# Narrower destination windows for the edge one-hots, and re-based semaphore counting in the full-width recount loop

A Trainium2 kernel in raw Bass, reviewed for correctness before it was run.

## The reference

~~~python
import numpy as np
import jax
import jax.numpy as jnp
def _softmax(x, axis=-1):
    return jax.nn.softmax(x, axis=axis)
def _gelu(x):
    return jax.nn.gelu(x, approximate=True)
def _silu(x):
    return jax.nn.silu(x)
def _sigmoid(x):
    return jax.nn.sigmoid(x)
def _layernorm(x, axis=-1, eps=1e-05):
    m = jnp.mean(x, axis=axis, keepdims=True)
    v = jnp.var(x, axis=axis, keepdims=True)
    return (x - m) / jnp.sqrt(v + eps)
def _scatter_add(tgt, idx, src, axis=0):
    return tgt.at[idx].add(src)
def _segment_sum(src, seg, n):
    return jax.ops.segment_sum(src, seg, n)
kernel_name = 'mk_gnn_preln_d1_gnn_r32_3ea862'
def setup_inputs(seed: int=0):
    np.random.seed(seed)
    _w = jnp.asarray
    def _rec_inputs():
        import jax
        import jax.numpy as jnp
        _gk = jax.random.key(seed)
        x = -0.0002928 + 1 * jax.random.normal(jax.random.fold_in(_gk, 1), (512, 256), jnp.float32)
        _s = jax.random.randint(jax.random.fold_in(_gk, 2), (8192,), 0, 512, jnp.int32)
        _d = jax.random.randint(jax.random.fold_in(_gk, 3), (8192,), 0, 512, jnp.int32)
        _loop = jnp.arange(512, dtype=jnp.int32)
        src = jnp.concatenate([_s, _d, _loop])
        dst = jnp.concatenate([_d, _s, _loop])
        _o = jnp.argsort(dst, stable=True)
        src = src[_o]
        dst = dst[_o]
        return (x, src, dst)
    x, src, dst = _rec_inputs()
    def _L0_gnn_setup():
        import jax, jax.numpy as jnp
        import numpy as np
        N_NODES = 512
        N_EDGES = 8192
        D_IN = 256
        D_OUT = 256
        key = jax.random.key(seed)
        k1, k2, k3, k4 = jax.random.split(key, 4)
        x = jax.random.normal(k1, (N_NODES, D_IN), dtype=jnp.float32)
        edge_index = jax.random.randint(k2, (2, N_EDGES), 0, N_NODES, dtype=jnp.int64)
        limit = float(np.sqrt(6.0 / (D_IN + D_OUT)))
        W = jax.random.uniform(k3, (D_OUT, D_IN), minval=-limit, maxval=limit, dtype=jnp.float32)
        B = jax.random.normal(k4, (D_OUT, D_IN), dtype=jnp.float32) * 0.02
        return {'x': x, 'edge_index': edge_index, 'W': W, 'B': B}
    _L0_gnn_all = _L0_gnn_setup()
    _L0_gnn_in = {k: v for k, v in _L0_gnn_all.items() if k in ('W', 'B')}
    del _L0_gnn_all
    return {'x': x, 'src': src, 'dst': dst, 'L0_gnn_W': _L0_gnn_in['W'], 'L0_gnn_B': _L0_gnn_in['B']}
def reference(x, src, dst, L0_gnn_W, L0_gnn_B):
    import jax
    import jax.numpy as jnp
    def _L0_gnn_ref(x, edge_index, W, B):
        import jax, jax.numpy as jnp
        import numpy as np
        N_NODES = 512
        N_EDGES = 8192
        D_IN = 256
        D_OUT = 256
        N = x.shape[0]
        src = edge_index[0]
        dst = edge_index[1]
        A = jnp.zeros((N, N), dtype=x.dtype).at[dst, src].set(1.0)
        deg = jnp.bincount(dst, length=N).astype(x.dtype)
        inv_deg = 1.0 / jnp.where(deg == 0, 1.0, deg)
        propagated = inv_deg[:, None] * (A @ x)
        return propagated @ W.T + x @ B.T
    edge_index = jnp.stack([src, dst])
    h = jnp.maximum(_layernorm(x, axis=-1), 0.0)
    x = x + _L0_gnn_ref(h, edge_index, L0_gnn_W, L0_gnn_B)
    return x
_drawn_inputs = setup_inputs
def setup_inputs(seed=0):
    import zlib
    import numpy as np
    out = dict(_drawn_inputs(seed))
    spreads = {}
    factors = {}
    for name, (base, spread) in spreads.items():
        noise = np.random.default_rng([zlib.crc32(name.encode()), seed]).standard_normal(out[name].shape)
        drawn = base * np.exp(spread * noise) if base else spread * noise
        out[name] = jnp.asarray(drawn.astype(out[name].dtype))
    for name, factor in factors.items():
        out[name] = (out[name] * factor).astype(out[name].dtype)
    return out
~~~

## The kernel before

This version passed the check below.

~~~python
import concourse.bass as bass
import concourse.mybir as mybir
P = 128
N = 512
D = 256
E = 16896
KB = N // P
T = E // P
FC = D // P
WIN = 24
LO = WIN * KB
COLS = P * KB
EPS = 1e-5
CHUNKS = [3, 6, 9] + [12] * 9 + [6]
STARTS = [sum(CHUNKS[:c]) for c in range(len(CHUNKS) + 1)]
def window_base(t):
    return min(max(round((P * t + P / 2) * N / E - WIN / 2), 0), N - WIN)
def chunk_of(t):
    return max(c for c in range(len(CHUNKS)) if STARTS[c] <= t)
LAST_TILE = [max(t for t in range(T) if window_base(t) < P * (k + 1)) for k in range(KB)]
def build(nc, edges, x, wb, out):
    fp32, bf16, i32, i16 = mybir.dt.float32, mybir.dt.bfloat16, mybir.dt.int32, mybir.dt.int16
    ALU, ACT, AX = mybir.AluOpType, mybir.ActivationFunctionType, mybir.AxisListType
    sb = lambda name, shape, dt: nc.alloc_sbuf_tensor(name, shape, dt)
    pb = lambda name: nc.alloc_psum_tensor(name, [P, COLS], fp32)
    sem = lambda name: nc.alloc_semaphore(name)
    zeros = sb("zeros", [P, COLS], bf16)
    ones = sb("ones", [P, P], fp32)
    ident = sb("ident", [P, P], fp32)
    iota = sb("iota", [P, P], i16)
    iota_all = sb("iota_all", [P, KB * COLS], i16)
    base_i = sb("base_i", [P, T], i32)
    base = sb("base", [P, T], fp32)
    half = sb("half", [P, KB], fp32)
    ed = sb("ed", [P, 2, T], i32)
    hi = sb("hi", [P, T], i32)
    lo = sb("lo", [P, T], i32)
    hi2 = sb("hi2", [P, T, 2], i16)
    rel2 = sb("rel2", [P, T, 2], i16)
    key = sb("key", [P, T], fp32)
    off = sb("off", [P, T], fp32)
    outside = sb("outside", [P, T], fp32)
    n_out = sb("n_out", [P, 1], fp32)
    bad = sb("bad", [1, 1], i32)
    hi_hot = sb("hi_hot", [P, T, P], bf16)
    lo_hot = sb("lo_hot", [P, T, LO], bf16)
    lo_full = sb("lo_full", [P, KB * COLS], bf16)
    xs = sb("xs", [P, KB, D], fp32)
    xz = sb("xz", [P, KB, D], fp32)
    wbs = sb("wbs", [P, FC, 2 * D], fp32)
    scratch = sb("scratch", [P, 2 * KB, D], bf16)
    xsum = sb("xsum", [P, KB], fp32)
    nmean = sb("nmean", [P, KB], fp32)
    vsum = sb("vsum", [P, KB], fp32)
    var = sb("var", [P, KB], fp32)
    rstd = sb("rstd", [P, KB], fp32)
    g = sb("g", [P, KB, D], fp32)
    gT = sb("gT", [P, FC, N], fp32)
    y = sb("y", [P, KB, D], fp32)
    zs = sb("zs", [P, KB, D], fp32)
    cnt = sb("cnt", [P, KB, COLS], fp32)
    adj = sb("adj", [P, KB, P, KB], fp32)
    pairs = sb("pairs", [P, KB, P, 2], fp32)
    dsum = sb("dsum", [P, KB, P], fp32)
    degc = sb("degc", [P, KB], fp32)
    inv = sb("inv", [P, KB], fp32)
    res = sb("res", [P, KB, D], fp32)
    bank = [pb(f"bank{k}") for k in range(KB)]
    py = [pb(f"py{j}") for j in range(2)]
    pz = [pb(f"pz{j}") for j in range(2)]
    s_x, s_e, s_w = sem("x_loaded"), sem("edges_loaded"), sem("weights_loaded")
    s_zero, s_iota, s_ident, s_basei, s_half = (sem(n) for n in (
        "zeros_ready", "iota_ready", "ident_ready", "base_iota", "half_ready"))
    s_prep, s_hi, s_lo = sem("dve_prep"), sem("hi_ready"), sem("lo_ready")
    s_sum, s_mean, s_g, s_sq, s_var, s_rstd = (sem(n) for n in (
        "xsum_ready", "mean_ready", "g_ready", "square_ready", "var_ready", "rstd_ready"))
    s_gt, s_gtc, s_y, s_yc, s_z, s_zc, s_xz = (sem(n) for n in (
        "gT_in_psum", "gT_ready", "y_in_psum", "y_ready", "z_in_psum", "z_ready", "xz_ready"))
    s_counts, s_cnt, s_adj, s_dsum, s_prod, s_deg, s_inv, s_res, s_out = (sem(n) for n in (
        "counts_in_psum", "counts_ready", "adj_ready", "degree_sums", "product_in_psum",
        "degrees_clamped", "inv_ready", "result_ready", "out_written"))
    s_pair = sem("degree_pairs")
    s_bp, s_bad, s_full, s_used, s_iall = (sem(n) for n in (
        "bad_in_psum", "bad_ready", "full_window_ready", "full_window_used", "iota_all_ready"))
    xv = x.rearrange("(k p) f -> p k f", p=P)
    ov = out.rearrange("(k p) f -> p k f", p=P)
    wv = wb.rearrange("(c p) f -> p c f", p=P)
    with nc.Block() as block:
        @block.sync
        def _(sp):
            sp.dma_start(ed[:, :, :], edges).then_inc(s_e, 16)
            sp.dma_start(wbs[:, :, :], wv).then_inc(s_w, 16)
            def store(k, rnd):
                sp.wait_ge(s_res, rnd * KB + k + 1)
                sp.dma_start(ov[:, k, :], res[:, k, :]).then_inc(s_out, 16)
            for k in range(KB):
                store(k, 0)
            sp.wait_ge(s_out, 16 * KB)
            sp.wait_ge(s_bad, 1)
            with sp.If(sp.value_load(bad[0:1, 0:1], min_val=0, max_val=E) > 0):
                for k in range(KB):
                    store(k, 1)
                sp.wait_ge(s_out, 32 * KB)
        @block.gpsimd
        def _(pool):
            pool.memset(zeros[:, :], 0.0).then_inc(s_zero, 1)
            pool.iota(base_i[:, :], [[P, T]], base=P // 2, channel_multiplier=0).then_inc(s_basei, 1)
            pool.iota(iota[:, :], [[1, P]], base=0, channel_multiplier=0,
                      allow_small_or_imprecise_dtypes=True).then_inc(s_iota, 1)
            pool.memset(ones[:, :], 1.0).then_inc(s_ident, 1)
            pool.memset(half[:, :], -0.5).then_inc(s_half, 1)
            pool.wait_ge(s_ident, 1)
            pool.affine_select(ident[:, :], ones[:, :], [[-1, P]], ALU.is_equal, 0.0, base=0,
                               channel_multiplier=1).then_inc(s_ident, 1)
            pool.wait_ge(s_sum, 1)
            pool.tensor_scalar(nmean[:, :], xsum[:, :], -1.0 / D, None, ALU.mult).then_inc(s_mean, 1)
            pool.wait_ge(s_sq, 1)
            pool.tensor_scalar(var[:, :], vsum[:, :], 1.0 / D, EPS, ALU.mult, ALU.add).then_inc(s_var, 1)
            pool.wait_ge(s_var, 1)
            pool.wait_ge(s_half, 1)
            pool.tensor_tensor(rstd[:, :], var[:, :], half[:, :], ALU.pow).then_inc(s_rstd, 1)
            def residual(k):
                pool.wait_ge(s_zc, k + 1)
                pool.tensor_tensor(xz[:, k, :], xs[:, k, :], zs[:, k, :], ALU.add).then_inc(s_xz, 1)
            def degree_sum(k, rnd):
                pool.wait_ge(s_cnt, rnd * KB + k + 1)
                if rnd:
                    pool.wait_ge(s_prod, KB)
                c = cnt[:, k, :].rearrange("p (d r) -> p d r", r=KB)
                pool.tensor_tensor(pairs[:, k, :, :], c[:, :, 0:2], c[:, :, 2:4], ALU.add).then_inc(s_pair, 1)
                pool.wait_ge(s_pair, rnd * KB + k + 1)
                pool.tensor_tensor(dsum[:, k, :], pairs[:, k, :, 0], pairs[:, k, :, 1],
                                   ALU.add).then_inc(s_dsum, 1)
            pool.wait_ge(s_x, 16)
            degree_sum(0, 0)
            for k in range(KB):
                residual(k)
            for k in range(1, KB):
                degree_sum(k, 0)
            pool.wait_ge(s_bad, 1)
            with pool.If(pool.value_load(bad[0:1, 0:1], min_val=0, max_val=E) > 0):
                pool.iota(iota_all[:, :], [[1, KB * COLS]], base=0, channel_multiplier=0,
                          allow_small_or_imprecise_dtypes=True).then_inc(s_iall, 1)
                for k in range(KB):
                    degree_sum(k, 1)
        @block.scalar
        def _(act):
            act.dma_start(xs[:, :, :], xv).then_inc(s_x, 16)
            act.wait_ge(s_x, 16)
            for k in range(KB):
                a = act.activation(scratch[:, k, :], xs[:, k, :], ACT.Copy, accum_out=xsum[:, k:k + 1])
            a.then_inc(s_sum, 1)
            act.wait_ge(s_mean, 1)
            for k in range(KB):
                act.activation(g[:, k, :], xs[:, k, :], ACT.Relu,
                               bias=nmean[:, k:k + 1]).then_inc(s_g, 1)
            for k in range(KB):
                a = act.activation(scratch[:, KB + k, :], xs[:, k, :], ACT.Square, bias=nmean[:, k:k + 1],
                                   accum_out=vsum[:, k:k + 1])
            a.then_inc(s_sq, 1)
            for j in range(FC):
                act.wait_ge(s_gt, j + 1)
                act.activation(gT[:, j, :], py[j][:, :], ACT.Copy).then_inc(s_gtc, 1)
            act.wait_ge(s_rstd, 1)
            def y_out(k):
                act.wait_ge(s_y, k // 2 + 1)
                act.activation(y[:, k, :], py[k // 2][:, k % 2 * D:k % 2 * D + D], ACT.Copy,
                               scale=rstd[:, k:k + 1]).then_inc(s_yc, 1)
            def z_out(k):
                act.wait_ge(s_z, k // 2 + 1)
                act.activation(zs[:, k, :], pz[k // 2][:, k % 2 * D:k % 2 * D + D], ACT.Copy,
                               scale=rstd[:, k:k + 1]).then_inc(s_zc, 1)
            def counts_out(k, rnd):
                act.wait_ge(s_counts, rnd * KB + k + 1)
                act.activation(cnt[:, k, :], bank[k][:, :], ACT.Copy).then_inc(s_cnt, 1)
            for k in range(KB):
                y_out(k)
            counts_out(0, 0)
            z_out(0)
            z_out(1)
            z_out(2)
            z_out(3)
            for k in range(1, KB):
                counts_out(k, 0)
            act.wait_ge(s_bad, 1)
            with act.If(act.value_load(bad[0:1, 0:1], min_val=0, max_val=E) > 0):
                for k in range(KB):
                    counts_out(k, 1)
        @block.vector
        def _(dve):
            dve.wait_ge(s_basei, 1)
            dve.tensor_scalar(base_i[:, :], base_i[:, :], N / E, -WIN / 2.0,
                              ALU.mult, ALU.add).then_inc(s_prep, 1)
            dve.wait_ge(s_prep, 1)
            dve.tensor_scalar(base[:, :], base_i[:, :], 0.0, float(N - WIN),
                              ALU.max, ALU.min).then_inc(s_prep, 1)
            dve.wait_ge(s_prep, 2)
            dve.tensor_scalar(base[:, :], base[:, :], float(KB), None, ALU.mult).then_inc(s_prep, 1)
            dve.wait_ge(s_e, 16)
            dve.tensor_scalar(hi[:, :], ed[:, 0, :], P - 1, None, ALU.bitwise_and).then_inc(s_prep, 1)
            dve.tensor_scalar(lo[:, :], ed[:, 0, :], P.bit_length() - 1, None,
                              ALU.arith_shift_right).then_inc(s_prep, 1)
            dve.wait_ge(s_prep, 4)
            dve.tensor_copy(hi2[:, :, :], hi[:, :, None].to_broadcast([P, T, 2])).then_inc(s_prep, 1)
            dve.wait_ge(s_prep, 5)
            dve.scalar_tensor_tensor(key[:, :], ed[:, 1, :], float(KB), lo[:, :],
                                     ALU.mult, ALU.add).then_inc(s_prep, 1)
            dve.wait_ge(s_prep, 7)
            dve.tensor_tensor(rel2[:, :, :], key[:, :, None].to_broadcast([P, T, 2]),
                              base[:, :, None].to_broadcast([P, T, 2]), ALU.subtract).then_inc(s_prep, 1)
            dve.wait_ge(s_iota, 1)
            dve.wait_ge(s_prep, 8)
            def one_hot(c, dst, idx, width, done):
                a, n, h = STARTS[c], CHUNKS[c], width // 2
                o = dst[:, a:a + n, :].rearrange("p t (h two) -> p t h two", two=2)
                i0 = iota[:, 0:width].rearrange("p (h two) -> p h two", two=2)[:, None, :, :] \
                    .to_broadcast([P, n, h, 2])
                i1 = idx[:, a:a + n, None, :].to_broadcast([P, n, h, 2])
                dve.tensor_tensor(o, i0, i1, ALU.is_equal).then_inc(done, 1)
            def adjacency(k, rnd):
                dve.wait_ge(s_cnt, rnd * KB + k + 1)
                if rnd:
                    dve.wait_ge(s_prod, KB)
                dve.tensor_scalar(adj[:, k, :, :], cnt[:, k, :].rearrange("p (d r) -> p d r", r=KB),
                                  1.0, None, ALU.min).then_inc(s_adj, 1)
            def result(k, rnd):
                n = rnd * KB + k
                dve.wait_ge(s_prod, n + 1)
                dve.tensor_scalar(degc[:, k:k + 1], bank[k][:, D:D + 1], 1.0, None,
                                  ALU.max).then_inc(s_deg, 1)
                dve.wait_ge(s_deg, n + 1)
                dve.reciprocal(inv[:, k:k + 1], degc[:, k:k + 1]).then_inc(s_inv, 1)
                dve.wait_ge(s_inv, n + 1)
                dve.wait_ge(s_xz, k + 1)
                if rnd:
                    dve.wait_ge(s_out, 16 * KB)
                dve.scalar_tensor_tensor(res[:, k, :], bank[k][:, 0:D], inv[:, k:k + 1],
                                         xz[:, k, :], ALU.mult, ALU.add).then_inc(s_res, 1)
            def count_outside():
                dve.tensor_scalar(off[:, :], rel2[:, :, 0], 0.0, LO - 1.0,
                                  ALU.max, ALU.min).then_inc(s_prep, 1)
                dve.wait_ge(s_prep, 9)
                dve.tensor_tensor(outside[:, :], off[:, :], rel2[:, :, 0], ALU.not_equal).then_inc(s_prep, 1)
                dve.wait_ge(s_prep, 10)
                dve.tensor_reduce(n_out[:, :], outside[:, :], AX.X, ALU.add).then_inc(s_prep, 1)
            adj_at = {chunk_of(min(LAST_TILE[k] + 8, T - 1)): k for k in range(KB - 1)}
            for c in range(len(CHUNKS)):
                one_hot(c, hi_hot, hi2, P, s_hi)
                one_hot(c, lo_hot, rel2, LO, s_lo)
                if c == 4:
                    count_outside()
                if c == 6:
                    dve.wait_ge(s_bp, 1)
                    dve.tensor_copy(bad[0:1, 0:1], pz[0][0:1, 0:1]).then_inc(s_bad, 1)
                if c in adj_at:
                    adjacency(adj_at[c], 0)
            for k in range(KB - 1):
                result(k, 0)
            adjacency(KB - 1, 0)
            result(KB - 1, 0)
            with dve.If(dve.value_load(bad[0:1, 0:1], min_val=0, max_val=E) > 0):
                dve.wait_ge(s_iall, 1)
                with dve.Fori(0, T) as t:
                    dve.wait_ge(s_used, t)
                    dve.tensor_scalar(lo_full[:, :], iota_all[:, :], key[:, bass.ds(t, 1)], None,
                                      ALU.is_equal).then_inc(s_full, 1)
                for k in range(KB):
                    adjacency(k, 1)
                for k in range(KB):
                    result(k, 1)
        @block.tensor
        def _(pe):
            def clear_counts():
                for k in range(KB):
                    pe.matmul(bank[k][:, :], zeros[:, 0:P], zeros[:, :], start=True, stop=False,
                              skip_group_check=True)
            def tile(t):
                b = window_base(t)
                cut = min(WIN, (b // P + 1) * P - b)
                last = None
                for d0, d1 in ((0, cut), (cut, WIN)):
                    if d0 < d1:
                        k, c0 = (b + d0) // P, (b + d0) % P * KB
                        last = pe.matmul(bank[k][:, c0:c0 + (d1 - d0) * KB], hi_hot[:, t, :],
                                         lo_hot[:, t, d0 * KB:d1 * KB], start=False,
                                         stop=False, skip_group_check=True)
                if t in LAST_TILE:
                    last.then_inc(s_counts, 1)
            def transposes(j):
                for k in range(KB):
                    if j == 0:
                        pe.wait_ge(s_g, k + 1)
                    m = pe.transpose(py[j][:, k * P:(k + 1) * P], g[:, k, j * P:(j + 1) * P], ident[:, :])
                m.then_inc(s_gt, 1)
            def dense(k, ps, half, done):
                for j in range(FC):
                    m = pe.matmul(ps[k // 2][:, k % 2 * D:k % 2 * D + D], gT[:, j, k * P:(k + 1) * P],
                                  wbs[:, j, half * D:half * D + D], start=(j == 0), stop=(j == FC - 1))
                if k % 2:
                    m.then_inc(done, 1)
            def sum_outside():
                pe.wait_ge(s_prep, 11)
                pe.matmul(pz[0][0:1, 0:1], n_out[:, :], ones[:, 0:1], start=True, stop=True).then_inc(s_bp, 1)
            def product(k, rnd):
                n = rnd * KB + k
                pe.wait_ge(s_adj, n + 1)
                for r in range(KB):
                    pe.matmul(bank[k][:, 0:D], adj[:, k, :, r], y[:, r, :], start=(r == 0),
                              stop=(r == KB - 1))
                pe.wait_ge(s_dsum, n + 1)
                pe.matmul(bank[k][:, D:D + 1], dsum[:, k, :], ones[:, 0:1], start=True,
                          stop=True).then_inc(s_prod, 1)
            pe.wait_ge(s_zero, 1)
            clear_counts()
            pe.wait_ge(s_ident, 2)
            product_at = {}
            for c in range(len(CHUNKS)):
                pe.wait_ge(s_hi, c + 1)
                pe.wait_ge(s_lo, c + 1)
                for t in range(STARTS[c], STARTS[c + 1]):
                    tile(t)
                if c == 2:
                    transposes(0)
                    transposes(1)
                if c == 5:
                    sum_outside()
                if c == 3:
                    pe.wait_ge(s_w, 16)
                    pe.wait_ge(s_gtc, 2)
                    for k in range(KB):
                        dense(k, py, 0, s_y)
                if c == 6:
                    pe.wait_ge(s_bad, 1)
                    for k in range(KB):
                        dense(k, pz, 1, s_z)
                if c == 8:
                    pe.wait_ge(s_yc, KB)
                    product(0, 0)
                if c == 10:
                    product(1, 0)
            product(2, 0)
            product(3, 0)
            pe.wait_ge(s_bad, 1)
            with pe.If(pe.value_load(bad[0:1, 0:1], min_val=0, max_val=E) > 0):
                pe.wait_ge(s_res, KB)
                clear_counts()
                with pe.Fori(0, T) as t:
                    pe.wait_ge(s_full, t + 1)
                    for k in range(KB):
                        m = pe.matmul(bank[k][:, :], hi_hot[:, bass.ds(t, 1), :].rearrange("p a b -> p (a b)"),
                                      lo_full[:, k * COLS:(k + 1) * COLS], start=False,
                                      stop=False, skip_group_check=True)
                    m.then_inc(s_used, 1)
                pe.nop().then_inc(s_counts, KB)
                for k in range(KB):
                    product(k, 1)
def kernel(**inputs):
    import numpy as np
    import concourse.bacc as bacc
    from concourse.bass_utils import run_bass_kernel_spmd
    x = np.ascontiguousarray(inputs["x"])
    w, b = np.asarray(inputs["L0_gnn_W"]), np.asarray(inputs["L0_gnn_B"])
    arrays = {
        "edges": np.ascontiguousarray(np.stack(
            [np.asarray(inputs[n]).reshape(T, P).T for n in ("src", "dst")], axis=1)),
        "x": x,
        "wb": np.ascontiguousarray(np.concatenate([w.T, b.T], axis=1)),
    }
    nc = bacc.Bacc("TRN2", target_bir_lowering=False, num_devices=1)
    aps = [nc.dram_tensor(n, a.shape, mybir.dt.from_np(a.dtype), kind="ExternalInput").ap()
           for n, a in arrays.items()]
    out = nc.dram_tensor("out", (N, D), mybir.dt.float32, kind="ExternalOutput").ap()
    build(nc, *aps, out)
    return run_bass_kernel_spmd(nc, [arrays], core_ids=[0]).results[0]["out"]
~~~

## The change

The edge list is sorted by destination, so each 128-edge tile only needs a one-hot over a small window of destination nodes. The version shrinks that window from 24 to 8 nodes, which cuts the vector engine's work on `lo_hot` and the width of the counting matmuls to a third. Edges outside their window are still counted, and a nonzero count sends all engines into the full-width recount. In that recount the handshake over `lo_full` now starts from one credit that the tensor engine posts after clearing the banks, and the vector engine waits for `t + 1`.

~~~diff
--- before.py
+++ after.py
@@ -6,9 +6,9 @@
 E = 16896
 KB = N // P
 T = E // P
 FC = D // P
-WIN = 24
+WIN = 8
 LO = WIN * KB
 COLS = P * KB
 EPS = 1e-5
 CHUNKS = [3, 6, 9] + [12] * 9 + [6]
@@ -260,9 +260,9 @@
             result(KB - 1, 0)
             with dve.If(dve.value_load(bad[0:1, 0:1], min_val=0, max_val=E) > 0):
                 dve.wait_ge(s_iall, 1)
                 with dve.Fori(0, T) as t:
-                    dve.wait_ge(s_used, t)
+                    dve.wait_ge(s_used, t + 1)
                     dve.tensor_scalar(lo_full[:, :], iota_all[:, :], key[:, bass.ds(t, 1)], None,
                                       ALU.is_equal).then_inc(s_full, 1)
                 for k in range(KB):
                     adjacency(k, 1)
@@ -343,8 +343,9 @@
             pe.wait_ge(s_bad, 1)
             with pe.If(pe.value_load(bad[0:1, 0:1], min_val=0, max_val=E) > 0):
                 pe.wait_ge(s_res, KB)
                 clear_counts()
+                pe.nop().then_inc(s_used, 1)
                 with pe.Fori(0, T) as t:
                     pe.wait_ge(s_full, t + 1)
                     for k in range(KB):
                         m = pe.matmul(bank[k][:, :], hi_hot[:, bass.ds(t, 1), :].rearrange("p a b -> p (a b)"),
~~~

## The check

The check is the build for the chip, then a run in the instruction-level simulator with its race detector on. The run must end, and the outputs must be finite and agree with the reference within bounds. The ways it can end:

A. it passes
B. a data race: two accesses to the same memory (SBUF, PSUM or DRAM) that nothing orders, a PSUM bank conflict among them
C. a semaphore race: a wait that different increments can meet, or an increment or clear that is not ordered with a wait and can change what the wait sees
D. deadlock or hang: instructions wait on each other for ever, whether the build finds the cycle, the simulator stops, or the run times out
E. NaN or inf turns up in an output or on the way
F. wrong values: finite, but they differ from the reference by more than the check allows
G. a read of memory that was never written or still holds another tile's data, or an access out of bounds
H. the build refuses the kernel: no space, an operand or instruction that the hardware rules do not allow, or a check of the builder such as low-precision accumulation
I. the chip stops the program with an error

## The review, before the run

**Does the recount run?** A tile spans about 128/33 = 3.9 nodes, so `WIN = 8` leaves about 2 nodes of slack on each side. With 16384 random destinations, the cumulative count near the middle has a standard deviation of about 64 edges, or 1.9 nodes. `WIN = 24` left about 10 nodes. So `bad` is almost surely positive now, and the `If` bodies on all five engines execute. This matters more than the window arithmetic.

**Window geometry.**
- `LO` is 32, and `iota[:, 0:width]` and `lo_hot` follow it.
- The base is round((128t+64)/33 − 4). A denominator of 33 never gives a tie, so host and device agree as before.
- The top base is 504, where `cut` is 8.
- `LAST_TILE` becomes 33, 66, 99, 131. Tile 34 has base 130, so bank 0 is finished at tile 33.

**Schedule shift.** `adj_at` moves k=0 from chunk 5 to chunk 4; k=1 and k=2 stay at 7 and 10. `adjacency(0,0)` needs `s_cnt` 1. That needs tile 33 (PE chunk 4, whose one-hots DVE has already issued) and `y_out`, which needs the dense step at c=3. Neither depends on `s_bad` or on later DVE chunks. `adjacency(1,0)` needs `z_out`, which follows the c=6 handshake that DVE has already passed. There is no cycle.

**`s_used` / `s_full` / `lo_full`.**
- PE posts 1 by `pe.nop().then_inc(s_used, 1)`, then one per trip.
- DVE trip t waits for `t + 1`: the credit plus t finished PE trips. So trip t overwrites `lo_full` only after the fourth matmul of trip t−1.
- PE trip t waits for `s_full` at t+1. The last DVE wait is 132, against a final value of 133.
- The credit comes after `pe.wait_ge(s_res, KB)`. DVE reaches `s_res` 4 in `result(KB - 1, 0)` before its `If`, so nothing hangs.
- The nop may fire before `clear_counts()` completes. That is harmless, since DVE touches only SBUF in the loop.
- Trip 0's matmul follows the credit through `s_full`, so the two kinds of increment are ordered.

**Round-1 reuse.**
- `bank`: the clear follows `s_res` 4, after all DVE reads.
- `cnt`: PE has seen `s_adj` 4 and `s_dsum` 4 before it posts `s_counts`, so ACT's overwrite is safe.
- `adj`, `pairs`, `dsum`: guarded by `wait_ge(s_prod, KB)`.
- `res`: guarded by `dve.wait_ge(s_out, 16 * KB)`. The second stores follow the same wait on SP.
- `iota_all`: guarded by `s_iall`.
- `product(k,1)` follows ACT's read of bank k through `s_cnt` and `s_adj`.
- The waits on `s_pair`, `s_deg`, `s_inv` and `s_cnt` all add `rnd * KB`, and the increments match.

**Least trusted line.** `pe.nop().then_inc(s_counts, KB)` follows the loop. It is the only thing ordering the last trip's four matmuls with `act.activation(cnt[:, k, :], bank[k][:, :], ACT.Copy)`. The Trainium skill's page "PSUM — Partial Sum Buffer" says a nop is handled by the sequencer, so its increment can precede completion of earlier matmuls. Earlier trips are covered by `s_used` and `s_full`; the last is not. A detector that models this would report a race on a bank. One that treats PE completion as in order, as it must for `last.then_inc(s_counts, 1)` on a matmul into the next bank, accepts it. Timing also favours correct values, because ACT copies banks in the order PE writes them. The line is old, but the passing version probably never executed it.

**Numerics.** Keys reach 2047, exact in int16 and fp32. Counts are exact in PSUM. The first-round result is finite (`degc` is at least 1) and is overwritten. Every bank column is written by the clear before it is read.

**Build.** `t + 1` in a register wait is already used by `pe.wait_ge(s_full, t + 1)`. The `If` and `Fori` bodies were already compiled.

The edit balances its counts, and the round-1 guards are complete apart from the nop.

A 66%, B 19%, C 4%, D 3%, E 1%, F 3%, G 2%, H 1%, I 1%

Forecast: A

## The result

The version failed with a data race.

~~~text
PsumBankConflict: PSUM bank conflict (core 0): Activation READ(bank0) and the earlier PE WRITE(bank0) both use PSUM bank 0, partitions 0-31, and nothing orders them: the earlier instruction is PE instruction #716 and engine Activation is only synchronized with PE instructions through #715. Two engines may not access one 2048-byte PSUM bank within the same 32-partition quadrant at the same time, reads included and whether or not their bytes overlap (here partitions 0-127 on PE and 0-127 on Activation): the bank is one single-ported RAM per partition and the hardware does not arbitrate. On trn2 the NEFF runs to completion and NRT reports TRAINIUM_NC_ERROR_TYPE_PSUM_COLLISION (NRT_EXEC_COMPLETED_WITH_ERR, code 1004), a colliding read can return corrupted data and a colliding Activation or DVE write is mostly dropped; measured for every pairing of a PE write, an Activation read or write and a DVE read or write in one block, clean across quadrants and across banks. Order the two with a semaphore wait, or put them on different banks. (neuron-cc's scheduler fences such pairs, in a pass concourse does not run; Tile serializes the accesses to each PSUM bank.)
Prior Instruction I-653 :  PE Matmult out=[dt.float32@bank0_set:[[512, 128], [1, 512]]] in=[dt.bfloat16@lo_full_set:[[2048, 128], [1, 512]], dt.bfloat16@hi_hot_set:R[PE_tmp_651][[16896, 128], [1, 128]]] start_tensor_calc=False stop_tensor_calc=False tile_size=(128, 128) tile_position=(0, 0) 
Current Instruction I-219 : ACT Activation wait:S[counts_in_psum]>=5 out=[dt.float32@cnt_set:[[2048, 128], [1, 512]]] in=[dt.float32@bank0_set:[[512, 128], [1, 512]], 0, 1, 0] func=ActivationFunctionType.Copy  update:S[counts_ready]++1
~~~

## The repair

A later version passed the same check. Against the failing version:

~~~diff
--- before.py
+++ after.py
@@ -171,7 +171,10 @@
                 act.activation(zs[:, k, :], pz[k // 2][:, k % 2 * D:k % 2 * D + D], ACT.Copy,
                                scale=rstd[:, k:k + 1]).then_inc(s_zc, 1)
             def counts_out(k, rnd):
-                act.wait_ge(s_counts, rnd * KB + k + 1)
+                if rnd:
+                    act.wait_ge(s_used, T + 1)
+                else:
+                    act.wait_ge(s_counts, k + 1)
                 act.activation(cnt[:, k, :], bank[k][:, :], ACT.Copy).then_inc(s_cnt, 1)
             for k in range(KB):
                 y_out(k)
@@ -352,7 +355,6 @@
                                       lo_full[:, k * COLS:(k + 1) * COLS], start=False,
                                       stop=False, skip_group_check=True)
                     m.then_inc(s_used, 1)
-                pe.nop().then_inc(s_counts, KB)
                 for k in range(KB):
                     product(k, 1)
 def kernel(**inputs):
~~~

## Which parts matter

Each of these was run through the same check:

- only the part of the repair at lines 174 to 174 (from `act.wait_ge(s_counts, rnd * KB + k + 1)`) of the failing version: passed the check
- only the part of the repair at lines 355 to 355 (from `pe.nop().then_inc(s_counts, KB)`) of the failing version: deadlocked ("DeadlockException: Deadlock detected! / simulate(): machine quiescent with 44 timeline(s) still parked — deadlock: /   core 0 I-140: parked on SemWait { wait: SyncWait { sync_type: semaphore, id: 125, ant_name: Some("counts_ready"), wait_mode: sem_ge_imm, wait_value: Some(5), wait_reg: None }, receive_overhead_ns: 8 }")

## Why

**The fault.** The recount loop on PE is followed by `pe.nop().then_inc(s_counts, KB)`. That increment is all that releases `act.wait_ge(s_counts, rnd * KB + k + 1)` in `counts_out(k, 1)`, which then reads `bank[k]`.

The Trainium skill's page "PSUM — Partial Sum Buffer" says a nop runs on the sequencer. The sequencer waits only until earlier instructions have been dispatched, so the increment is no sign that the matmuls before it have finished.

**How the message comes about.** `s_counts` stands at 4 after round 0, since tiles 33, 66, 99 and 131 each post 1. The nop raises it to 8, and ACT wakes on `S[counts_in_psum]>=5` for k = 0.

What ACT inherits through the nop is what PE itself has waited for. In trip t = 131, PE waits for `s_full` ≥ 132. DVE posted that after waiting for `s_used` ≥ 132, which is the credit plus trips 0 to 130. So everything up to the last matmul of trip 130 is known to be done, and nothing later is.

The matmul count agrees with the message, taking each `pe.matmul` or `pe.transpose` as one instruction numbered from 1:
- First clear: 4.
- Counting matmuls: 132 tiles plus 6 that straddle a bank boundary (tiles 32, 33, 65, 66, 98, 99), which makes 138.
- Transposes 8, dense 16, `sum_outside` 1, products 20.
- Second clear: 4. The sum so far is 191.
- Trips 0 to 130: 131 × 4 = 524, which reaches 715.

Instruction #715 is therefore the last matmul of trip 130. Instruction #716 is the k = 0 matmul of trip 131, which writes bank 0 from `lo_full`, as the tool prints. Banks 1 to 3 have the same gap behind the same nop; the tool stopped at the first.

**Why it appeared now.** The nop line is older than the change. The message proves that the `If` body ran, so with `WIN = 8` some edges fell outside their windows.

The edit to the handshake is neutral. `wait_ge(s_used, t)` without a credit and `wait_ge(s_used, t + 1)` with one credit both mean t finished trips. The earlier version carried the same nop and passed, so it presumably never entered the recount. No run restored `WIN = 24` with the new handshake, nor forced the old version into the recount.

**The repair.** The round-1 wait becomes `act.wait_ge(s_used, T + 1)`. The value 133 is the credit plus 132 trips, and its last increment rides on the k = 3 matmul of trip 131. Such an increment fires when that matmul completes. The page "TensorE: Matmul & The Clock Gate" says matmuls complete in program order, so all four banks are finished. This is a real order and does not merely silence the check.

The part run with this wait alone passed, so this line is the cure. Deleting the nop is only cleaning up. Done alone it deadlocks: `s_counts` stays at 4, ACT cannot pass its wait for 5 at k = 0, and `s_cnt` never reaches 5. The waiter printed on `counts_ready` ≥ 5 comes after that, in `degree_sum(0, 1)`.

The other nop, the new `pe.nop().then_inc(s_used, 1)`, stays in the passing version. It only lets DVE write `lo_full` in SBUF and vouches for no matmul result.

## On a chip

Yes, it could do harm: the PSUM skill page calls matmul, nop increment, then a read of PSUM by another engine unsafe, and says that a collision on one bank and quadrant ends with status 1004 and mostly wrong data in the read. Whether the two accesses would overlap in this kernel on a given run is not shown, since nothing was run on a chip.

## The review in hindsight

The review named the cause and chose another letter. It called `pe.nop().then_inc(s_counts, KB)` the least trusted line, cited the rule that a nop's increment can precede completion, and saw that only the last trip was uncovered. It then gave B 19%.

The step that went wrong is "One that treats PE completion as in order, as it must for `last.then_inc(s_counts, 1)` on a matmul into the next bank, accepts it." In-order completion helps when the increment is attached to a matmul, because it then fires when that matmul completes. A nop is not in that sequence, as the cited page says, so the comparison does not carry over.

"Timing also favours correct values" is no ordering either. The line `m.then_inc(s_used, 1)`, just above the nop, showed what a completion increment looks like, and ACT never waited on it.

The review was right that the recount would now run and that the credit arithmetic balances. It also saw that the old line had probably never executed, which was a reason to trust it less.

## What to carry to other kernels

When a change makes a fallback branch run for the first time, check every line of that branch as if it were new; an earlier pass shows that skipped code builds, and nothing about how it runs. For each semaphore that releases a read of PSUM, find the instruction that carries the increment: on the producing matmul it marks completion, on a trailing nop with no covering wait or drain between the two it does not. In a loop with a two-way handshake, look at the last trip separately, because the next trip's wait that covers the others does not exist for it.
